# A change to a kernel

A Trainium2 kernel in raw Bass. Each change is traced through the code before it is run; then its result is given, and at the end why.

## The inputs

From the reference program:

~~~python
kernel_name = 'mk_vit_tower_postln_d2_tok_img768_r4_b79022'
~~~

The reference program's inputs, by name, type and shape:

~~~text
x: float32 [32, 3, 96, 96]
L0_tok_W: float32 [768, 192]
L0_tok_b: float32 [192]
L0_tok_positions: float32 [1, 192, 14, 14]
L0_tok_cls_embedding: float32 [1, 1, 192]
L0_attn_qkv_w: float32 [576, 192]
L0_attn_qkv_b: float32 [576]
L0_attn_ln_g: float32 [192]
L0_attn_ln_b: float32 [192]
L0_ffn_ln1_w: float32 [192]
L0_ffn_ln2_w: float32 [192]
L0_ffn_c_attn_w: float32 [576, 192]
L0_ffn_c_proj_w: float32 [192, 192]
L0_ffn_w_g: float32 [8, 192]
L0_ffn_c_fc: float32 [8, 192, 768]
L0_ffn_c_proj_e: float32 [8, 768, 192]
L1_attn_scale: float32 [12]
L1_attn_w_qkv: float32 [576, 192]
L1_attn_w_proj: float32 [192, 192]
L1_attn_b_proj: float32 [192]
L1_ffn_attn_q: float32 [4, 192, 768]
L1_ffn_attn_k: float32 [4, 192, 768]
L1_ffn_attn_v: float32 [4, 192, 768]
L1_ffn_attn_o: float32 [4, 768, 192]
L1_ffn_ffn_wi: float32 [4, 192, 768]
L1_ffn_ffn_wo: float32 [4, 768, 192]
L1_ffn_ln1: float32 [4, 192]
L1_ffn_ln2: float32 [4, 192]
L1_ffn_ln_f: float32 [192]
L1_ffn_rel_emb: float32 [32, 12]
L1_ffn_gate_w: float32 [2, 192, 8]
L1_ffn_moe_w1: float32 [2, 8, 192, 768]
L1_ffn_moe_w2: float32 [2, 8, 768, 192]
~~~

## The kernel

This version passes the check below. Parts that the changes do not touch are left out, as marked.

~~~python
from contextlib import ExitStack
import numpy as np
import concourse.bass as bass
from concourse import mybir
ALU = mybir.AluOpType
ACT = mybir.ActivationFunctionType
AX = mybir.AxisListType
F32 = mybir.dt.float32
BF16 = mybir.dt.bfloat16
I32 = mybir.dt.int32
U32 = mybir.dt.uint32
B, CIN, IMGSZ, PATCH = 32, 3, 96, 16
GRID = IMGSZ // PATCH
NTOK = GRID * GRID + 1
C = 192
KC = C // 2
H = 12
IPG = 3
TG = IPG * NTOK
G = -(-B // IPG)
# ... lines 21 to 24 left out
F = 768
FC = F // 128
E = 8
TOP_K = 2
CAP = TOP_K * T_REAL // E
CAP += CAP % 2
# ... lines 31 to 36 stand in the diff
RSQRT_SEED = 1597463007.0
NEIGH, CAUSAL, DIAG, T5 = 0, 1, 2, 3
NATT = 3 + LAYERS
class Att:
    def __init__(self, a):
        self.a = a
        self.t5 = a >= T5
        self.d = T5_D if self.t5 else SMALL_D
        self.rows = 64 if self.t5 else 32
        self.per_chunk = 128 // self.rows
        self.chunks = H // self.per_chunk
        self.items = self.chunks // 3
        self.proj = a != NEIGH
        self.pe_mask = not self.t5
        self.och = 128 if self.t5 else KC
        self.ochunks = H * self.d // self.och
# ... lines 53 to 64 left out
def ffn_runs(f):
    if f == 0:
        return list(range(E))
    return [-1] + (list(range(E)) if f - 1 in MOE_LAYERS else [])
def is_moe(f):
    return f == 0 or f - 1 in MOE_LAYERS
def att_order(a):
    s = ATTS[a]
    def qkv(g):
        return [[("Q", g, j)] for j in range(s.items)] + [[("K", g, j)] for j in range(s.items)] + \
               [[("V", g, j)] for j in range(s.items)]
    out = []
    if a == 0:
        out += [("TOK", 0), ("TOK", 1)]
    out.append(("A", 0))
    for x in qkv(0):
        out += x
# ... lines 82 to 137 stand in the diff
            key = (st, *step)
            if step[0] in ("TOK", "Q", "K", "V", "OT", "Y", "U"):
                proj[key] = len(proj)
            elif step[0] in ("S", "L", "CNT", "D"):
# ... lines 142 to 159 stand in the diff
R_LNG, R_LNB, R_BPROJ, R_LNF, R_POS, R_TOKB = range(6)
GAIN = {("att", 1): 0, ("ffn", 0): 1}
for _l in range(LAYERS):
    GAIN[("att", T5 + _l)] = 2 + 2 * _l
    GAIN[("ffn", 1 + _l)] = 3 + 2 * _l
NGAIN = 2 + 2 * LAYERS
WG = {0: 0, 2: 1, 4: 2}
QK_SMALL = 4 * 32 * 3
AWB_W = 4 * 2 * QK_SMALL + 2 * C
AWC_W = 2 * 2 * QK_SMALL + 2 * C + 2 * C
AWE_W = 3 * 2 * F
WO_W = FC * C
def tower(nc, patches, tok_w, consts, rows, gains, gates_w, head_scale, bias_src, edge,
          aw_neigh, aw_causal, aw_diag, aw_t5, wo_t5, w1_all, w2_all, out):
    with ExitStack() as ctx:
        def sb(name, shape, dt=F32):
            return ctx.enter_context(nc.sbuf_tensor(name, shape, dt))
        def ps(name, shape):
            return ctx.enter_context(nc.psum_tensor(name, shape, F32))
        def sem(name):
            return ctx.enter_context(nc.semaphore(name))
        x = sb("x", [TG, G, C])
        held = sb("held", [TG, G, C])
        xn = sb("xn", [TG, G, C])
# ... lines 184 to 186 left out
        tokw = sb("tokw", [128, PCH, C])
        const = sb("const", [TG, K_WIDTH])
        row = sb("row", [TG, 6, C])
        gain = sb("gain", [KC, 2, NGAIN])
        gatew = sb("gatew", [KC, 2, 3, E])
        hscale = sb("hscale", [KC, QK_SMALL])
        identb = sb("identb", [TG, TG], BF16)
        maskb = sb("maskb", [TG, 3, 3, TG], BF16)
        relbias = sb("relbias", [TG, H, TG])
        aw = sb("aw", [128, 2, AWE_W])
        wo = sb("wo", [128, 2, WO_W])
        w1 = sb("w1", [KC, FW_RING, 2 * F])
# ... lines 199 to 207 stand in the diff
        hid = sb("hid", [128, 2, FC, 4 * TG])
# ... lines 209 to 219 stand in the diff
        atf = sb("atf", [TG, G, 2])
        gap = sb("gap", [TG, G])
        egap = sb("egap", [TG, G])
        p1 = sb("p1", [TG, G])
        p2 = sb("p2", [TG, G])
        hot1 = sb("hot1", [TG, G, E])
        hot2 = sb("hot2", [TG, G, E])
        both = sb("both", [TG, G, E])
        cnt = sb("cnt", [TG, 2, G, E])
        cw = sb("cw", [TG, G, E])
# ... lines 230 to 233 left out
        ps_pt = ps("ps_pt", [128, 512])
        ps_o = ps("ps_o", [128, 2, 512])
        const_in = sem("const_in")
        patch_in = [sem(f"patch_in{i}") for i in range(PATCH_RING)]
        aw_in = [sem(f"aw_in{i}") for i in range(2)]
# ... lines 239 to 245 stand in the diff
        proj_taken = [sem(f"proj_taken{i}") for i in range(2)]
        score_full = sem("score_full")
        score_taken = [sem(f"score_taken{i}") for i in range(2)]
        shifted = sem("shifted")
        prob_ready = sem("prob_ready")
        pt_full = sem("pt_full")
        pt_taken = sem("pt_taken")
        o_full = sem("o_full")
        o_ready = sem("o_ready")
        gap_ready = sem("gap_ready")
# ... lines 256 to 262 stand in the diff
        band = const[:, K_BAND:K_BAND + TG]
        before_m = const[:, K_BEFORE:K_BEFORE + TG]
        ones_m = const[:, K_ONES:K_ONES + TG]
        iota = const[:, K_IOTA:K_IOTA + G * E].rearrange("p (g e) -> p g e", g=G)
        def aw_part(slot, at, n):
            return aw[:, slot, at:at + 2 * n].rearrange("p (c n) -> p c n", c=2)
        def tokens(g, n=1):
            return slice(g * TG, (g + n) * TG)
        def v_of(a):
            return v64 if ATTS[a].t5 else v16
        def unit(a, g, u):
            return (a * G + g) * 4 + u
        NCONST = 10
        def last_item(table, st):
            return max(n for key, n in table.items() if key[0] == st)
        block = ctx.enter_context(nc.Block())
        @block.sync
        def _(sp):
            for dst, src in ((const[:], consts), (tokw[:], tok_w), (row[:], rows), (gain[:], gains),
                             (gatew[:], gates_w), (hscale[:], head_scale), (relbias[:], bias_src),
                             (xband[KC:KC + 1, 0, 0, :], edge), (xband[KC:KC + 1, 1, 0, :], edge),
                             (onesr[:], consts[0:1, K_ONES:K_ONES + 2])):
                sp.dma_start(dst, src).then_inc(const_in, 16)
            def load_patch(g):
                if g >= PATCH_RING:
                    sp.wait_ge(proj_full, PROJ[(("att", 0), "TOK", g - PATCH_RING)] + 1)
                sp.dma_start(patch[:, g % PATCH_RING, :, :], patches[g]).then_inc(patch_in[g % PATCH_RING], 16)
            def load_aw(a):
                if a >= 2:
                    st = ("att", a - 2)
                    sp.wait_ge(proj_full, last_item(PROJ, st) + 1)
                src = (aw_neigh, aw_causal, aw_diag)[a] if a < T5 else aw_t5[a - T5]
                sp.dma_start(aw[0:src.shape[0], a % 2, 0:src.shape[1]], src).then_inc(aw_in[a % 2], 16)
                if a >= T5:
                    sp.dma_start(wo[:, a % 2, :], wo_t5[a - T5]).then_inc(aw_in[a % 2], 16)
            def load_fw(r):
                s = r % FW_RING
                if r >= FW_RING:
                    f = max(f for f in RUN0 if RUN0[f] <= r - FW_RING)
                    k = r - FW_RING - RUN0[f]
                    sp.wait_ge(score_full, SCORE[(("ffn", f), "D", k, G - 1)] + 1)
                sp.dma_start(w1[:, s, :], w1_all[r]).then_inc(fw_in[s], 16)
                sp.dma_start(w2[:, s, :], w2_all[r]).then_inc(fw_in[s], 16)
            for g in range(PATCH_RING):
                load_patch(g)
            load_aw(0)
            for g in range(PATCH_RING, G):
                load_patch(g)
            load_aw(1)
            for r in range(FW_RING):
                load_fw(r)
            for st in stages():
                if st[0] == "att" and st[1] + 2 < NATT:
                    load_aw(st[1] + 2)
                if st[0] == "ffn":
                    for k in range(len(ffn_runs(st[1]))):
                        if RUN0[st[1]] + k + FW_RING < NRUNS:
# ... lines 320 to 326 stand in the diff
        def _(pe):
            def proj_bank(key):
                n = PROJ[key]
                if n >= 2:
                    pe.wait_ge(proj_taken[n % 2], n // 2)
                return ps_proj[:, n % 2, :]
            def proj_out(key):
                n = PROJ[key]
                pe.wait_ge(proj_taken[n % 2], n // 2 + 1)
            def score_bank(key):
                n = SCORE[key]
                if n >= 2:
                    pe.wait_ge(score_taken[n % 2], n // 2)
# ... lines 340 to 346 stand in the diff
                for c in range(2):
                    last = pe.transpose(ps_turn[0:KC, c * TG:(c + 1) * TG], src[:, g, c * KC:(c + 1) * KC], ident)
                if st == ("att", NEIGH):
                    for c in range(2):
                        last = pe.matmul(ps_turn[0:KC, (2 + c) * TG:(3 + c) * TG], src[:, g, c * KC:(c + 1) * KC],
                                         band, start=True, stop=True)
                last.then_inc(turn_full, 1)
            def att_step(st, step):
                a = st[1]
                s = ATTS[a]
                kind, g = step[0], step[1]
                par = g % 2
                key = (st, *step)
                if kind == "A":
                    turn(st, g)
                elif kind == "TOK":
                    bank = proj_bank(key)
                    pe.wait_ge(patch_in[g % PATCH_RING], 16 * (g // PATCH_RING + 1))
                    for c in range(PCH):
                        last = pe.matmul(bank[0:TG, 0:C], patch[:, g % PATCH_RING, c, :], tokw[:, c, :],
                                         start=(c == 0), stop=(c == PCH - 1))
                    last.then_inc(proj_full, 1)
                elif kind in ("Q", "K"):
                    j = step[2]
                    bank = proj_bank(key)
                    pe.wait_ge(xt_ready, TURNED[(st, "A", g)] + 1)
# ... lines 373 to 378 left out
                    for i in range(3):
                        m = 3 * j + i
                        terms = []
                        for w, banded in parts:
                            for c in range(2):
                                k = KC + 1 if a == NEIGH and c == 0 else KC
                                src = xband[0:k, par, c, :] if banded else xt[0:k, c, tokens(g)]
                                terms.append((w[0:k, c, m * 128:(m + 1) * 128], src))
                        for n, (w, src) in enumerate(terms):
                            last = pe.matmul(bank[:, i * TG:(i + 1) * TG], w, src, start=(n == 0),
                                             stop=(n == len(terms) - 1))
                    last.then_inc(proj_full, 1)
                elif kind == "V":
# ... lines 392 to 394 left out
                    at = (4 if s.t5 or a != NEIGH else 8) * (F if s.t5 else QK_SMALL)
                    w = aw_part(a % 2, at, width)
                    n = width // s.items
                    for c in range(2):
                        k = KC + 1 if a == NEIGH and c == 0 else KC
                        last = pe.matmul(bank[0:TG, 0:n], xt[0:k, c, tokens(g)], w[0:k, c, j * n:(j + 1) * n],
                                         start=(c == 0), stop=(c == 1))
                    last.then_inc(proj_full, 1)
                elif kind == "S":
                    u = step[2]
                    bank = score_bank(key)
                    if u == 0:
                        for what in ("Q", "K", "V"):
                            for j in range(s.items):
# ... lines 409 to 412 left out
                    for i, (c, p) in enumerate(s.heads(u)):
                        last = pe.matmul(bank[0:TG, i * TG:(i + 1) * TG], qt[p:p + s.rows, par, c, :],
                                         kt[p:p + s.rows, par, c, :], start=not s.pe_mask, stop=True,
                                         skip_group_check=True)
                    last.then_inc(score_full, 1)
                elif kind == "PT":
                    u = step[2]
                    n = unit(a, g, u)
                    pe.wait_ge(prob_ready, n + 1)
# ... lines 422 to 428 stand in the diff
                    pe.wait_ge(pt_taken, unit(a, g, u) + 1)
                    if u == 0 and a * G + g:
                        pe.wait_ge(o_ready, a * G + g)
                    v = v_of(a)
# ... lines 433 to 439 stand in the diff
                elif kind == "OT":
                    j = step[2]
                    bank = proj_bank(key)
                    pe.wait_ge(o_ready, a * G + g + 1)
                    n = s.ochunks // s.items
                    for i in range(n):
                        m = j * n + i
                        last = pe.transpose(bank[0:s.och, i * TG:(i + 1) * TG],
                                            o[:, par, m * s.och:(m + 1) * s.och], ident)
                    last.then_inc(proj_full, 1)
                elif kind == "Y":
                    bank = proj_bank(key)
                    for j in range(s.items):
                        proj_out((st, "OT", g, j))
                    if s.t5:
                        w = wo[:, a % 2, :].rearrange("p (c n) -> p c n", c=FC)
                    else:
                        w = aw_part(a % 2, 4 * QK_SMALL + 2 * C, C)
                    for c in range(s.ochunks):
                        last = pe.matmul(bank[0:TG, 0:C], ot[0:s.och, par, c, :], w[0:s.och, c, :],
                                         start=(c == 0), stop=(c == s.ochunks - 1))
                    last.then_inc(proj_full, 1)
            def ffn_step(st, step):
                f = st[1]
                kind = step[0]
# ... lines 465 to 467 left out
                elif kind == "L":
                    g = step[1]
                    bank = score_bank(key)
                    pe.wait_ge(xt_ready, TURNED[(st, "A", g)] + 1)
                    for c in range(2):
                        last = pe.matmul(bank[0:TG, 0:E], xt[0:KC, c, tokens(g)], gatew[:, c, WG[f], :],
                                         start=(c == 0), stop=(c == 1))
                    last.then_inc(score_full, 1)
                elif kind == "CNT":
# ... lines 477 to 479 left out
                    pe.matmul(bank[0:TG, 0:G * E], before_m, rhs, start=True, stop=True)
                    pe.matmul(bank[0:TG, G * E:2 * G * E], ones_m, rhs, start=True, stop=True).then_inc(score_full, 1)
                elif kind == "U":
                    _, k, b, m = step
                    r = RUN0[f] + k
                    slot = r % FW_RING
                    bank = proj_bank(key)
                    if m == 0 and b == 0:
                        pe.wait_ge(fw_in[slot], 32 * (r // FW_RING + 1))
                        if k == 0:
                            pe.wait_ge(xt_ready, TURNED[(st, "A", G - 1)] + 1)
                    g0, n = BLOCKS[b]
                    w = w1[:, slot, :].rearrange("p (c n) -> p c n", c=2)
                    for c in range(2):
                        last = pe.matmul(bank[:, 0:n * TG], w[:, c, m * 128:(m + 1) * 128], xt[0:KC, c, tokens(g0, n)],
                                         start=(c == 0), stop=(c == 1))
                    last.then_inc(proj_full, 1)
                elif kind == "D":
                    _, k, g = step
                    r = RUN0[f] + k
                    slot = r % FW_RING
                    bank = score_bank(key)
                    b = min(g // 4, 2)
                    if g == BLOCKS[b][0]:
                        for m in range(FC - 2, FC):
                            proj_out((st, "U", k, b, m))
                    at = (g - BLOCKS[b][0]) * TG
                    w = w2[:, slot, :].rearrange("p (c n) -> p c n", c=FC)
                    for m in range(FC):
                        last = pe.matmul(bank[0:TG, 0:C], hid[:, (3 * r + b) % 2, m, at:at + TG], w[:, m, :],
                                         start=(m == 0), stop=(m == FC - 1))
                    last.then_inc(score_full, 1)
            pe.wait_ge(const_in, 16 * NCONST)
            pe.wait_ge(setup_done, 1)
# ... lines 514 to 523 left out
        def _(act):
# ... lines 525 to 528 left out
            def turned(st, g):
                n = TURNED[(st, "A", g)]
                act.wait_ge(turn_full, n + 1)
                if st in GAIN:
                    for c in range(2):
                        last = act.activation(xt[0:KC, c, tokens(g)], ps_turn[0:KC, c * TG:(c + 1) * TG], ACT.Copy,
                                              scale=gain[:, c, GAIN[st]:GAIN[st] + 1])
                else:
                    last = act.activation(xt[0:KC, :, tokens(g)],
                                          ps_turn[0:KC, 0:2 * TG].rearrange("p (c n) -> p c n", c=2), ACT.Copy)
                    if st == ("att", NEIGH):
                        last = act.activation(xband[0:KC, g % 2, :, :],
                                              ps_turn[0:KC, 2 * TG:4 * TG].rearrange("p (c n) -> p c n", c=2), ACT.Copy)
                last.then_inc(xt_ready, 1)
            act.wait_ge(const_in, 16 * NCONST)
            act.wait_ge(setup_done, 1)
            gates = 0
            for st in stages():
                for step in order(st):
                    kind = step[0]
                    key = (st, *step)
                    if kind == "A":
                        turned(st, step[1])
                    elif kind in ("Q", "K"):
                        bank, taken = take_proj(key)
                        j = step[2]
# ... lines 555 to 569 stand in the diff
                        act.activation(probt[:, u % 2, :, :], ps_pt[0:TG, 0:3 * TG].rearrange("p (c n) -> p c n", c=3),
                                       ACT.Copy).then_inc(pt_taken, 1)
                    elif kind == "OT":
                        bank, taken = take_proj(key)
                        _, g, j = step
                        s = ATTS[st[1]]
                        n = s.ochunks // s.items
                        act.activation(ot[0:s.och, g % 2, j * n:(j + 1) * n, :],
                                       bank[0:s.och, 0:n * TG].rearrange("p (c n) -> p c n", c=n),
                                       ACT.Copy).then_inc(taken, 1)
                    elif kind == "GATE":
                        gates += 1
                        act.wait_ge(gap_ready, gates)
                        act.activation(egap[:], gap[:], ACT.Exp).then_inc(egap_ready, 1)
                    elif kind == "U":
                        bank, taken = take_proj(key)
                        _, k, b, m = step
                        r = RUN0[st[1]] + k
# ... lines 588 to 593 stand in the diff
            def link(ins):
                steps[0] += 1
                ins.then_inc(dve_step, 1)
                dve.wait_ge(dve_step, steps[0])
# ... lines 598 to 626 stand in the diff
                return ps_proj[:, n % 2, :], proj_taken[n % 2], n // 2 + 1
            def take_score(key):
                n = SCORE[key]
                dve.wait_ge(score_full, n + 1)
                return ps_score[:, n % 2, :], score_taken[n % 2], n // 2 + 1
            def softmax_shift(st, step, t5_units):
# ... lines 633 to 639 stand in the diff
                link(dve.tensor_reduce(negmax[:], scores, AX.X, ALU.max, negate=True))
                ins = dve.tensor_tensor(dst, scores, negmax[:].unsqueeze(2).to_broadcast([TG, 3, TG]), ALU.add)
                if ATTS[a].t5:
                    tell(ins, shifted, unit(a - T5, g, u) + 1)
                else:
                    tell(ins, taken, value)
            def divide(a, g):
# ... lines 647 to 649 left out
                view = ps_o[0:TG, :, 0:n].rearrange("p b (h d) -> p b h d", h=6)
                link(dve.reciprocal(rden[:].rearrange("p (b h) -> p b h", b=2), view[:, :, :, s.d]))
                for b in range(2):
                    ins = dve.tensor_tensor(
                        o[:, g % 2, b * 6 * s.d:(b + 1) * 6 * s.d].rearrange("p (h d) -> p h d", h=6),
                        view[:, b, :, 0:s.d],
                        rden[:, 6 * b:6 * b + 6].unsqueeze(2).to_broadcast([TG, 6, s.d]), ALU.mult)
# ... lines 657 to 675 stand in the diff
                for i in range(3):
                    link(dve.tensor_copy(maskb[:, a, i, :], const[:, at:at + TG]))
            link(dve.tensor_tensor(relbias[:], relbias[:],
                                   const[:, K_BLOCK:K_BLOCK + TG].unsqueeze(1).to_broadcast([TG, H, TG]), ALU.add))
            link(dve.memset(v64[:], 1.0))
# ... lines 681 to 687 stand in the diff
                k = KC + 1 if a == NEIGH else KC
                if a == NEIGH:
                    s = float(SMALL_D) ** -0.5
                    link(dve.tensor_scalar(aw[0:k, 0, 0:n], aw[0:k, 0, 0:n], 1.2 * s, None, ALU.mult))
                    ins = dve.tensor_scalar(aw[0:k, 0, n:2 * n], aw[0:k, 0, n:2 * n], -0.2 * s, None, ALU.mult)
                elif a == CAUSAL:
                    ins = dve.tensor_scalar(aw[0:k, 1, 0:n], aw[0:k, 1, 0:n], float(SMALL_D) ** -0.5, None, ALU.mult)
                else:
                    w = aw_part(0, 0, QK_SMALL)[0:k]
                    ins = dve.tensor_tensor(w, w, hscale[:].unsqueeze(1).to_broadcast([k, 2, QK_SMALL]), ALU.mult)
                tell(ins, aw_scaled, a + 1)
            gates = 0
            for st in stages():
                if st[0] == "att" and st[1] < T5:
                    scale_weights(st[1])
                for step in order(st):
                    kind = step[0]
                    key = (st, *step)
                    if kind == "TOK":
# ... lines 707 to 722 stand in the diff
                    elif kind == "PV" and step[2] == 3:
# ... lines 724 to 749 stand in the diff
                        tell(dve.tensor_copy(logit[:, g, :], bank[0:TG, 0:E]), taken, value)
                        link(dve.max(best[:, g, :], logit[:, g, :]))
                        link(dve.max_index(best_at[:, g, :], best[:, g, :], logit[:, g, :]))
                        if g == G - 1:
                            link(dve.tensor_copy(atf[:], best_at[:, :, 0:2]))
                            for k, hot in enumerate((hot1, hot2)):
                                link(dve.tensor_tensor(hot[:], iota, atf[:, :, k:k + 1].to_broadcast([TG, G, E]),
                                                       ALU.is_equal))
                            if st[1] == 0:
                                tell(dve.tensor_tensor(both[:], hot1[:], hot2[:], ALU.add), hot_ready, 1)
                    elif kind == "CNT":
                        bank, taken, value = take_score(key)
                        tell(dve.tensor_copy(cnt[:].rearrange("p a g e -> p (a g e)"), bank[0:TG, 0:2 * G * E]),
                             taken, value)
# ... lines 764 to 766 left out
                    elif kind == "GATE":
# ... lines 768 to 776 left out
                        if st[1] == 0:
                            link(dve.scalar_tensor_tensor(
                                out=cw[:].rearrange("p g e -> p (g e)"),
                                in0=cnt[:, 0, :, :].rearrange("p g e -> p (g e)"), scalar=float(CAP),
                                in1=cw[:].rearrange("p g e -> p (g e)"), op0=ALU.is_lt, op1=ALU.mult))
                    elif kind == "D":
                        _, k, g = step
                        f = st[1]
                        runs = ffn_runs(f)
                        bank, taken, value = take_score(key)
                        e = runs[k]
                        if e < 0:
                            ins = dve.tensor_tensor(x[:, g, :], bank[0:TG, 0:C], x[:, g, :], ALU.add)
                        else:
                            ins = dve.scalar_tensor_tensor(out=x[:, g, :], in0=bank[0:TG, 0:C],
                                                           scalar=cw[:, g, e:e + 1], in1=x[:, g, :], op0=ALU.mult,
# ... lines 793 to 799 stand in the diff
    z = np.zeros((G * IPG, NTOK, PD), np.float32)
    p = x.reshape(B, CIN, GRID, PATCH, GRID, PATCH).transpose(0, 2, 4, 1, 3, 5).reshape(B, GRID * GRID, PD)
    z[:B, 1:] = p
    patches = z.reshape(G, TG, PCH, 128).transpose(0, 3, 2, 1)
# ... lines 804 to 837 left out
    hs = np.broadcast_to(np.repeat(f["L1_attn_scale"], 32)[None], (KC, QK_SMALL))
# ... lines 839 to 896 left out
~~~

## The check

Each version is built for the chip and then run in the instruction-level simulator with its race detector on. The run must end, and the outputs must be finite and agree with the reference within bounds. A version can fail by a data race, a semaphore race, a deadlock, NaN or inf, wrong values, a read of memory that it has not written, or a refusal by the build. The simulator fills memory that was never written with NaN and refuses most reads of bytes that still belong to an earlier tile.

## Change 1, to the kernel above

~~~diff
--- before.py
+++ after.py
@@ -31,6 +31,7 @@
 LAYERS = 4
 MOE_LAYERS = (1, 3)
 NEG = -1.0e30
+LN_EPS, RMS_EPS = 1e-5, 1e-6
 SMALL_D = C // H
 T5_D = 64
 BLOCKS = [(0, 4), (4, 4), (8, 3)]
@@ -82,56 +83,92 @@
     if a == 0:
         out.append(("TOK", 2))
     out.append(("A", 1))
-    for g in range(G):
-        fill = []
-        if s.proj and g >= 1:
-            fill += [[("OT", g - 1, j)] for j in range(s.items)]
-        if g + 1 < G:
-            fill += qkv(g + 1)
-        if a == 0 and g + 3 < G:
-            fill.append([("TOK", g + 3)])
-        if s.proj and g >= 1:
-            fill.append([("Y", g - 1)])
-        if g + 2 < G:
-            fill.append([("A", g + 2)])
-        main = [[("S", g, 0), ("S", g, 1)], [("PT", g, 0)], [("S", g, 2)], [("PV", g, 0), ("PT", g, 1)],
-                [("S", g, 3)], [("PV", g, 1), ("PT", g, 2)], [("PV", g, 2)], [("PT", g, 3)], [("PV", g, 3)]]
-        gaps = [0, 2, 4, 6, 7]
-        n, k = len(fill), 0
-        for i, m in enumerate(main):
-            out += m
-            if i in gaps:
-                upto = n * (gaps.index(i) + 1) // len(gaps)
-                for x in fill[k:upto]:
-                    out += x
-                k = upto
-    if s.proj:
-        out += [("OT", G - 1, j) for j in range(s.items)] + [("Y", G - 1)]
+    units = 4 * G
+    for n in range(units + 3):
+        g, u = divmod(n, 4)
+        if u == 0:
+            fill = []
+            if s.proj and 2 <= g:
+                fill += [[("OT", g - 2, j)] for j in range(s.items)]
+            if a == 0 and g + 3 < G:
+                fill.append([("TOK", g + 3)])
+            more = qkv(g + 1) if g + 1 < G else []
+            fill += more[:len(more) // 2]
+            if s.proj and 2 <= g:
+                fill.append([("Y", g - 2)])
+            fill += more[len(more) // 2:]
+            if a in (NEIGH, DIAG) and g >= 3:
+                fill.append([("N2", g - 3)])
+            if g + 2 < G:
+                fill.append([("A", g + 2)])
+            count, given, gap = len(fill), 0, 0
+        steps = []
+        if n < units:
+            steps.append([("S", g, u)])
+        if 1 <= n <= units:
+            steps.append([("E", (n - 1) // 4, (n - 1) % 4)])
+        if 2 <= n < units + 2:
+            steps.append([("PT", (n - 2) // 4, (n - 2) % 4)])
+        if 3 <= n:
+            steps.append([("PV", (n - 3) // 4, (n - 3) % 4)])
+        gaps = 4 * len(steps)
+        for x in steps:
+            out += x
+            if x[0][0] == "E":
+                continue
+            gap += 1
+            upto = -(-count * gap // 12)
+            for y in fill[given:upto]:
+                out += y
+            given = max(given, min(upto, count))
+        if u == 3:
+            for y in fill[given:]:
+                out += y
+            given = count
+    for y in fill[given:]:
+        out += y
+    last = [G - 2, G - 1] if s.proj else []
+    if s.proj and ("Y", G - 2) in out:
+        last = [G - 1]
+    for g in last:
+        out += [("OT", g, j) for j in range(s.items)] + [("Y", g)]
+    if a in (NEIGH, DIAG):
+        out += [("N2", g) for g in range(G) if ("N2", g) not in out]
     return out
 def ffn_order(f):
     out = []
-    for g in range(G):
-        out.append(("A", g))
-        if is_moe(f):
-            out.append(("L", g))
-    if f == 0:
-        out.append(("CNT",))
-    if is_moe(f):
-        out.append(("GATE",))
     runs = ffn_runs(f)
-    blocks = [(k, b) for k in range(len(runs)) for b in range(len(BLOCKS))]
     before = []
-    for k, b in blocks:
-        for m in range(FC):
-            out.append(("U", k, b, m))
-            if m and before:
-                out.append(before.pop(0))
-        before = [("D", k, g) for g in range(BLOCKS[b][0], sum(BLOCKS[b]))]
-    return out + before
+    for k in range(len(runs)):
+        for b, (g0, n) in enumerate(BLOCKS):
+            if k == 0 and not (f == 0 and b == 2):
+                for g in range(g0, g0 + n):
+                    out.append(("A", g))
+                    if f == 0:
+                        out.append(("L", g))
+            if f == 0 and (k, b) == (0, 1):
+                out += [("U", k, b, m) for m in range(FC)]
+                for g in range(BLOCKS[2][0], G):
+                    out += [("A", g), ("L", g)]
+                out += [("CNT",), ("GATE",)] + before
+                before = [("D", k, g) for g in range(g0, g0 + n)]
+                continue
+            for m in range(FC):
+                out.append(("U", k, b, m))
+                if m and before:
+                    out.append(before.pop(0))
+            out += before
+            before = [("D", k, g) for g in range(g0, g0 + n)]
+            if f and is_moe(f) and (k, b) == (0, 2):
+                out += [("L", g) for g in range(G)] + [("GATE",)]
+    out += before
+    if f == LAYERS:
+        out += [("N2", g) for g in range(G)]
+    return out
 def order(stage):
     return att_order(stage[1]) if stage[0] == "att" else ffn_order(stage[1])
 def numbered():
-    proj, score, turned, ready = {}, {}, {}, {}
+    proj, score, turned, ready, norms = {}, {}, {}, {}, {}
     every = stages()
     for st, after in zip(every, every[1:] + [None]):
         for step in order(st):
@@ -142,18 +179,19 @@
                 score[key] = len(score)
             elif step[0] == "A":
                 turned[key] = len(turned)
-            if step[0] == "TOK":
-                ready[(st, step[1])] = len(ready)
-            elif after and (step[0] == "Y" or (st == ("att", NEIGH) and step[0] == "PV" and step[2] == 3)
-                            or (step[0] == "D" and step[1] == len(ffn_runs(st[1])) - 1)):
-                ready[(after, step[2] if step[0] == "D" else step[1])] = len(ready)
-    return proj, score, turned, ready
-PROJ, SCORE, TURNED, READY = numbered()
+            if step[0] in ("TOK", "Y", "N2") or (st == ("att", NEIGH) and step[0] == "PV" and step[2] == 3) \
+                    or (step[0] == "D" and step[1] == len(ffn_runs(st[1])) - 1):
+                g = step[2] if step[0] == "D" else step[1]
+                norms[(st, step[0], g)] = len(norms)
+                ready[(st if step[0] == "TOK" else after, g)] = len(norms) - 1
+    return proj, score, turned, ready, norms
+PROJ, SCORE, TURNED, READY, NORMS = numbered()
+NORM_RING = 6
 RUN0 = {0: 0}
 for _f in range(LAYERS):
     RUN0[_f + 1] = RUN0[_f] + len(ffn_runs(_f))
 NRUNS = RUN0[LAYERS] + len(ffn_runs(LAYERS))
-FW_RING = 3
+FW_RING = 2
 PATCH_RING = 3
 K_IDENT, K_BAND, K_BLOCK, K_CAUSAL, K_DIAG, K_BEFORE, K_ONES, K_IOTA = [TG * i for i in range(8)]
 K_WIDTH = 7 * TG + G * E
@@ -199,9 +237,9 @@
         w2 = sb("w2", [128, FW_RING, FC * C])
         qt = sb("qt", [128, 2, 6, TG])
         kt = sb("kt", [128, 2, 6, TG])
-        v64 = sb("v64", [TG, 2, H, T5_D + 1])
-        v16 = sb("v16", [TG, 2, H, SMALL_D + 1])
-        prob = sb("prob", [TG, 2, 3, TG])
+        v64 = sb("v64", [TG, 3, H, T5_D + 1])
+        v16 = sb("v16", [TG, 3, H, SMALL_D + 1])
+        prob = sb("prob", [TG, 3, 3, TG])
         probt = sb("probt", [TG, 2, 3, TG])
         o = sb("o", [TG, 2, F])
         ot = sb("ot", [128, 2, 6, TG])
@@ -209,11 +247,11 @@
         negmax = sb("negmax", [TG, 3])
         rden = sb("rden", [TG, H])
         stat = sb("stat", [TG, 6])
-        mv = sb("mv", [TG, 2])
-        var = sb("var", [TG, 1])
-        rs = sb("rs", [TG, 1])
-        tmp = sb("tmp", [TG, 1])
-        wide = sb("wide", [TG, C])
+        mv = sb("mv", [TG, NORM_RING, 2])
+        var = sb("var", [TG, NORM_RING])
+        rs = sb("rs", [TG, NORM_RING])
+        tmp = sb("tmp", [TG, 2])
+        wide = sb("wide", [TG, NORM_RING, C])
         logit = sb("logit", [TG, G, E])
         best = sb("best", [TG, G, 8])
         best_at = sb("best_at", [TG, G, 8], U32)
@@ -239,7 +277,9 @@
         fw_in = [sem(f"fw_in{i}") for i in range(FW_RING)]
         setup_done = sem("setup_done")
         aw_scaled = sem("aw_scaled")
-        xn_ready = sem("xn_ready")
+        stats_ready = sem("stats_ready")
+        norm_done = sem("norm_done")
+        pool_step = sem("pool_step")
         turn_full = sem("turn_full")
         xt_ready = sem("xt_ready")
         proj_full = sem("proj_full")
@@ -256,7 +296,6 @@
         egap_ready = sem("egap_ready")
         hot_ready = sem("hot_ready")
         gate_ready = sem("gate_ready")
-        out_ready = sem("out_ready")
         out_done = sem("out_done")
         dve_step = sem("dve_step")
         ident = const[:, K_IDENT:K_IDENT + TG]
@@ -320,7 +359,7 @@
                             load_fw(RUN0[st[1]] + k + FW_RING)
             for g in range(G):
                 n = min(TG, T_REAL - g * TG)
-                sp.wait_ge(out_ready, g + 1)
+                sp.wait_ge(norm_done, READY[(None, g)] + 1)
                 sp.dma_start(out[g * TG:g * TG + n, :], xn[0:n, g, :]).then_inc(out_done, 16)
             sp.wait_ge(out_done, 16 * G)
         @block.tensor
@@ -340,7 +379,7 @@
                 return ps_score[:, n % 2, :]
             def turn(st, g):
                 n = TURNED[(st, "A", g)]
-                pe.wait_ge(xn_ready, READY[(st, g)] + 1)
+                pe.wait_ge(norm_done, READY[(st, g)] + 1)
                 if n:
                     pe.wait_ge(xt_ready, n)
                 src = x if st == ("att", DIAG) else xn
@@ -422,7 +461,7 @@
                     if n:
                         pe.wait_ge(pt_taken, n)
                     for i in range(3):
-                        last = pe.transpose(ps_pt[0:TG, i * TG:(i + 1) * TG], prob[:, u % 2, i, :], ident)
+                        last = pe.transpose(ps_pt[0:TG, i * TG:(i + 1) * TG], prob[:, n % 3, i, :], ident)
                     last.then_inc(pt_full, 1)
                 elif kind == "PV":
                     u = step[2]
@@ -433,7 +472,7 @@
                     for i, (c, p) in enumerate(s.heads(u)):
                         h = s.head(c, p)
                         at = (h % 6) * (s.d + 1)
-                        last = pe.matmul(ps_o[0:TG, h // 6, at:at + s.d + 1], probt[:, u % 2, i, :], v[:, par, h, :],
+                        last = pe.matmul(ps_o[0:TG, h // 6, at:at + s.d + 1], probt[:, u % 2, i, :], v[:, (a * G + g) % 3, h, :],
                                          start=True, stop=True, skip_group_check=True)
                     if u == 3:
                         last.then_inc(o_full, 1)
@@ -555,15 +594,15 @@
                         dst = qt if kind == "Q" else kt
                         act.activation(dst[:, step[1] % 2, 3 * j:3 * j + 3, :],
                                        bank[:, 0:3 * TG].rearrange("p (c n) -> p c n", c=3), ACT.Copy).then_inc(taken, 1)
-                    elif kind == "S":
+                    elif kind == "E":
                         _, g, u = step
                         a = st[1]
-                        n = SCORE[key]
+                        n = SCORE[(st, "S", g, u)]
                         if ATTS[a].t5:
                             act.wait_ge(shifted, unit(a - T5, g, u) + 1)
                         else:
                             act.wait_ge(score_taken[n % 2], n // 2 + 1)
-                        act.activation(prob[:, u % 2, :, :], prob[:, u % 2, :, :], ACT.Exp).then_inc(prob_ready, 1)
+                        act.activation(prob[:, unit(a, g, u) % 3, :, :], prob[:, unit(a, g, u) % 3, :, :], ACT.Exp).then_inc(prob_ready, 1)
                     elif kind == "PT":
                         _, g, u = step
                         act.wait_ge(pt_full, unit(st[1], g, u) + 1)
@@ -588,6 +627,54 @@
                         n = BLOCKS[b][1] * TG
                         func = ACT.Relu if ffn_runs(st[1])[k] < 0 else ACT.Gelu
                         act.activation(hid[:, (3 * r + b) % 2, m, 0:n], bank[:, 0:n], func).then_inc(taken, 1)
+        @block.gpsimd
+        def _(pool):
+            steps = [0]
+            def link(ins):
+                steps[0] += 1
+                ins.then_inc(pool_step, 1)
+                pool.wait_ge(pool_step, steps[0])
+            pool.wait_ge(const_in, 16 * NCONST)
+            pool.wait_ge(setup_done, 1)
+            for (st, kind, g), n in NORMS.items():
+                m = n % NORM_RING
+                v, r, t = var[:, m:m + 1], rs[:, m:m + 1], tmp[:, 0:1]
+                pool.wait_ge(stats_ready, n + 1)
+                for _ in range(3):
+                    link(pool.tensor_tensor(t, r, r, ALU.mult))
+                    link(pool.tensor_tensor(t, t, v, ALU.mult))
+                    link(pool.tensor_scalar(t, t, -0.5, 1.5, ALU.mult, ALU.add))
+                    link(pool.tensor_tensor(r, r, t, ALU.mult))
+                mean, xg, xng = mv[:, m, 0:1], x[:, g, :], xn[:, g, :]
+                def centred(dst, src):
+                    return pool.tensor_scalar(dst, src, mean, r, ALU.subtract, ALU.mult)
+                def scaled(dst, src):
+                    return pool.tensor_scalar(dst, src, r, None, ALU.mult)
+                if kind == "TOK":
+                    link(centred(xng, xg))
+                    link(pool.tensor_tensor(xng, xng, row[:, R_LNG, :], ALU.mult))
+                    last = pool.tensor_tensor(xng, xng, row[:, R_LNB, :], ALU.add)
+                elif kind == "N2":
+                    if st == ("att", NEIGH):
+                        last = centred(xng, xg)
+                    elif st == ("att", DIAG):
+                        last = scaled(xng, xg)
+                    else:
+                        last = centred(xng, held[:, g, :])
+                elif st in (("att", NEIGH), ("att", DIAG)):
+                    link(centred(xg, wide[:, m, :]))
+                    last = pool.tensor_copy(held[:, g, :], xg)
+                elif st == ("ffn", 0):
+                    last = centred(xg, wide[:, m, :])
+                elif st == ("att", CAUSAL):
+                    last = centred(xng, xg)
+                elif st == ("ffn", LAYERS):
+                    link(scaled(xng, xg))
+                    link(pool.tensor_tensor(xng, xng, row[:, R_LNF, :], ALU.mult))
+                    last = pool.tensor_tensor(held[:, g, :], held[:, g, :], xng, ALU.add)
+                else:
+                    last = scaled(xng, xg)
+                last.then_inc(norm_done, 1)
         @block.vector
         def _(dve):
             steps = [0]
@@ -598,29 +685,25 @@
             def tell(ins, which, value):
                 ins.then_inc(which, 1)
                 dve.wait_ge(which, value)
-            def stats(src):
+            def start_norm(key, src, rms, eps):
+                n = NORMS[key]
+                m = n % NORM_RING
+                if rms is None:
+                    rms = False
                 link(dve.bn_stats(stat[:], src))
-                link(dve.bn_aggr(mv[:], stat[:]))
-            def rsqrt(eps):
-                link(dve.tensor_scalar(var[:], var[:], eps, None, ALU.add))
-                link(dve.tensor_scalar(rs[:].bitcast(I32), var[:].bitcast(I32), -0.5, RSQRT_SEED, ALU.mult, ALU.add))
-                for _ in range(3):
-                    link(dve.tensor_tensor(tmp[:], rs[:], rs[:], ALU.mult))
-                    link(dve.scalar_tensor_tensor(out=tmp[:], in0=tmp[:], scalar=-0.5, in1=var[:], op0=ALU.mult,
-                                                  op1=ALU.mult))
-                    link(dve.scalar_tensor_tensor(out=rs[:], in0=tmp[:], scalar=1.5, in1=rs[:], op0=ALU.add,
-                                                  op1=ALU.mult))
-            def layer_norm(dst, src, eps=1e-5):
-                stats(src)
-                link(dve.tensor_copy(var[:], mv[:, 1:2]))
-                rsqrt(eps)
-                return dve.tensor_scalar(dst, src, mv[:, 0:1], rs[:], ALU.subtract, ALU.mult)
-            def rms_norm(dst, src, eps=1e-6):
-                stats(src)
-                link(dve.scalar_tensor_tensor(out=var[:], in0=mv[:, 0:1], scalar=mv[:, 0:1], in1=mv[:, 1:2],
-                                              op0=ALU.mult, op1=ALU.add))
-                rsqrt(eps)
-                return dve.tensor_scalar(dst, src, rs[:], None, ALU.mult)
+                link(dve.bn_aggr(mv[:, m, :], stat[:]))
+                v, r = var[:, m:m + 1], rs[:, m:m + 1]
+                if rms:
+                    link(dve.scalar_tensor_tensor(out=mv[:, m, 1:2], in0=mv[:, m, 0:1], scalar=mv[:, m, 0:1],
+                                                  in1=mv[:, m, 1:2], op0=ALU.mult, op1=ALU.add))
+                link(dve.tensor_scalar(v, mv[:, m, 1:2], eps, None, ALU.add))
+                tell(dve.tensor_scalar(r.bitcast(I32), v.bitcast(I32), -0.5, RSQRT_SEED, ALU.mult, ALU.add),
+                     stats_ready, n + 1)
+            def norm_slot(key):
+                n = NORMS[key]
+                if n >= NORM_RING:
+                    dve.wait_ge(norm_done, n - NORM_RING + 1)
+                return n % NORM_RING
             def take_proj(key):
                 n = PROJ[key]
                 dve.wait_ge(proj_full, n + 1)
@@ -633,7 +716,7 @@
                 a, (_, g, u) = st[1], step
                 bank, taken, value = take_score((st, *step))
                 scores = bank[0:TG, 0:3 * TG].rearrange("p (h k) -> p h k", h=3)
-                dst = prob[:, u % 2, :, :]
+                dst = prob[:, unit(a, g, u) % 3, :, :]
                 if ATTS[a].t5:
                     tell(dve.tensor_tensor(dst, scores, relbias[:, 3 * u:3 * u + 3, :], ALU.add), taken, value)
                     scores = dst
@@ -657,19 +740,6 @@
                     if b == 0:
                         link(ins)
                 tell(ins, o_ready, a * G + g + 1)
-            def turn_number(st, g):
-                return READY[(st, g)] + 1
-            def after_ffn(f, g):
-                if f == 0:
-                    link(dve.tensor_tensor(wide[:], held[:, g, :], x[:, g, :], ALU.add))
-                    tell(layer_norm(x[:, g, :], wide[:]), xn_ready, turn_number(("att", DIAG), g))
-                elif f < LAYERS:
-                    tell(rms_norm(xn[:, g, :], x[:, g, :]), xn_ready, turn_number(("att", T5 + f), g))
-                else:
-                    link(rms_norm(wide[:], x[:, g, :]))
-                    link(dve.tensor_tensor(wide[:], wide[:], row[:, R_LNF, :], ALU.mult))
-                    link(dve.tensor_tensor(wide[:], wide[:], held[:, g, :], ALU.add))
-                    tell(layer_norm(xn[:, g, :], wide[:]), out_ready, g + 1)
             dve.wait_ge(const_in, 16 * NCONST)
             link(dve.tensor_copy(identb[:], ident))
             for a, at in enumerate((K_BLOCK, K_CAUSAL, K_DIAG)):
@@ -681,7 +751,7 @@
             link(dve.memset(v16[:], 1.0))
             link(dve.memset(xt[KC:KC + 1, 0, :], 1.0))
             link(dve.tensor_tensor(row[:, R_POS, :], row[:, R_POS, :], row[:, R_TOKB, :], ALU.add))
-            tell(dve.memset(tmp[:], 0.0), setup_done, 1)
+            tell(dve.memset(rden[:], 0.0), setup_done, 1)
             def scale_weights(a):
                 dve.wait_ge(aw_in[a % 2], 16 * (a // 2 + 1))
                 n = 2 * QK_SMALL
@@ -707,16 +777,14 @@
                         g = step[1]
                         bank, taken, value = take_proj(key)
                         tell(dve.tensor_tensor(x[:, g, :], bank[0:TG, 0:C], row[:, R_POS, :], ALU.add), taken, value)
-                        link(layer_norm(xn[:, g, :], x[:, g, :]))
-                        link(dve.tensor_tensor(xn[:, g, :], xn[:, g, :], row[:, R_LNG, :], ALU.mult))
-                        tell(dve.tensor_tensor(xn[:, g, :], xn[:, g, :], row[:, R_LNB, :], ALU.add),
-                             xn_ready, turn_number(st, g))
+                        norm_slot((st, "TOK", g))
+                        start_norm((st, "TOK", g), x[:, g, :], False, LN_EPS)
                     elif kind == "V":
                         _, g, j = step
                         bank, taken, value = take_proj(key)
                         s = ATTS[st[1]]
                         hs = H // s.items
-                        tell(dve.tensor_copy(v_of(st[1])[:, g % 2, j * hs:(j + 1) * hs, 0:s.d],
+                        tell(dve.tensor_copy(v_of(st[1])[:, (st[1] * G + g) % 3, j * hs:(j + 1) * hs, 0:s.d],
                                              bank[0:TG, 0:hs * s.d].rearrange("p (h d) -> p h d", h=hs)), taken, value)
                     elif kind == "S":
                         softmax_shift(st, step, 0)
@@ -724,26 +792,30 @@
                         g = step[1]
                         divide(st[1], g)
                         if st[1] == NEIGH:
-                            link(dve.tensor_tensor(wide[:], o[:, g % 2, 0:C], x[:, g, :], ALU.add))
-                            link(layer_norm(x[:, g, :], wide[:]))
-                            link(dve.tensor_copy(held[:, g, :], x[:, g, :]))
-                            tell(layer_norm(xn[:, g, :], x[:, g, :]), xn_ready, turn_number(("att", CAUSAL), g))
+                            m = norm_slot((st, "PV", g))
+                            link(dve.tensor_tensor(wide[:, m, :], o[:, g % 2, 0:C], x[:, g, :], ALU.add))
+                            start_norm((st, "PV", g), wide[:, m, :], False, LN_EPS)
                     elif kind == "Y":
                         g, a = step[1], st[1]
                         bank, taken, value = take_proj(key)
                         y = bank[0:TG, 0:C]
+                        m = norm_slot((st, "Y", g))
                         if a == DIAG:
-                            tell(dve.scalar_tensor_tensor(out=wide[:], in0=x[:, g, :], scalar=2.0, in1=y, op0=ALU.mult,
-                                                          op1=ALU.add), taken, value)
-                            link(dve.tensor_tensor(wide[:], wide[:], row[:, R_BPROJ, :], ALU.add))
-                            link(layer_norm(x[:, g, :], wide[:]))
-                            link(dve.tensor_copy(held[:, g, :], x[:, g, :]))
-                            tell(rms_norm(xn[:, g, :], x[:, g, :]), xn_ready, turn_number(("att", T5), g))
+                            tell(dve.scalar_tensor_tensor(out=wide[:, m, :], in0=x[:, g, :], scalar=2.0, in1=y,
+                                                          op0=ALU.mult, op1=ALU.add), taken, value)
+                            link(dve.tensor_tensor(wide[:, m, :], wide[:, m, :], row[:, R_BPROJ, :], ALU.add))
+                            start_norm((st, "Y", g), wide[:, m, :], False, LN_EPS)
                         else:
                             tell(dve.tensor_tensor(x[:, g, :], y, x[:, g, :], ALU.add), taken, value)
-                            norm = layer_norm if a == CAUSAL else rms_norm
-                            f = 0 if a == CAUSAL else a - T5 + 1
-                            tell(norm(xn[:, g, :], x[:, g, :]), xn_ready, turn_number(("ffn", f), g))
+                            start_norm((st, "Y", g), x[:, g, :], a >= T5, RMS_EPS if a >= T5 else LN_EPS)
+                    elif kind == "N2":
+                        g = step[1]
+                        before = "PV" if st == ("att", NEIGH) else "Y" if st[0] == "att" else "D"
+                        dve.wait_ge(norm_done, NORMS[(st, before, g)] + 1)
+                        norm_slot((st, "N2", g))
+                        rms = st == ("att", DIAG)
+                        src = held[:, g, :] if st[0] == "ffn" else x[:, g, :]
+                        start_norm((st, "N2", g), src, rms, RMS_EPS if rms else LN_EPS)
                     elif kind == "L":
                         g = step[1]
                         bank, taken, value = take_score(key)
@@ -793,7 +865,12 @@
                                                            op1=ALU.add)
                         tell(ins, taken, value)
                         if k == len(runs) - 1:
-                            after_ffn(f, g)
+                            m = norm_slot((st, "D", g))
+                            if f == 0:
+                                link(dve.tensor_tensor(wide[:, m, :], held[:, g, :], x[:, g, :], ALU.add))
+                                start_norm((st, "D", g), wide[:, m, :], False, LN_EPS)
+                            else:
+                                start_norm((st, "D", g), x[:, g, :], True, RMS_EPS)
 def lay_out(inp):
     f = {k: np.asarray(v) for k, v in inp.items()}
     x = f["x"]
~~~

### Trace

1. The diff, in order.
 - Constants: adds `LN_EPS, RMS_EPS`.
 - `att_order`: a 3-deep pipeline S(n), E(n-1), PT(n-2), PV(n-3); OT/Y lag two groups; N2 added for NEIGH and DIAG.
 - `ffn_order`: A and L moved into the block loop; N2 added for `f == LAYERS`.
 - `numbered`: adds `NORMS`; READY becomes an index into it. `NORM_RING = 6`, `FW_RING` 3 to 2.
 - Buffers: v64, v16, prob get 3 slots; mv, var, rs, wide get 6; tmp gets 2 columns.
 - Semaphores: xn_ready and out_ready go; stats_ready, norm_done, pool_step arrive.
 - sync and tensor: wait norm_done; prob index `n % 3`, v index `(a * G + g) % 3`.
 - scalar: Exp moves to E. gpsimd: a new block finishes the norms.
 - vector: `start_norm`, `norm_slot`, N2; the setup memset goes to rden.

2. Space. G = 11, C = 192, TG = 111. Growth per partition: v64 3120 bytes, v16 816, prob 1332, wide 3840, small tiles under 100: about 9.2 KB. The weight ring gives back 1536*4 + 1152*4 = 10752 bytes. The total falls, so space closes.

3. prob, 3 slots. DVE writes `prob[:, unit(a, g, u) % 3]` after `score_full` of S(n). The last reader of that slot is transpose PT(n-3). PE emits PT(n-3) in iteration n-1, before S(n), and the Trainium skill (TensorE page) states that MATMULs start and complete in program order. A transpose is a matmul there, so score_full covers it. Exp(n-3) is covered by the PT wait on prob_ready. For n = 3: PT(0) in iteration 2, S(3) in iteration 3. Closed.

4. probt keeps `u % 2`. Within an iteration PE does PT(m), then PV(m-1); PV(m-2) came one iteration earlier. ACT writes probt after pt_full of PT(m), so PV(m-2) is done. Closed by `act.wait_ge(pt_full, ...)`.

5. v, 3 slots. V(g+1) goes out in fill g and lands in the slot of g-2, whose last reader PV(g-2,3) is iteration 4(g-2)+6 = 4g-2, before iteration 4g. DVE's copy waits for proj_full of V(g+1), issued later by PE. Closed. qt and kt: Q(g+1) overwrites the slot of g-1, last read by S(g-1,3) at iteration 4g-1. Closed.

6. o and ot. Divide(g) runs in iteration 4g+6 and reuses the slot of g-2; OT(g-2) sits in fill g, flushed by the end of iteration 4g+3. PV(g,3), which raises o_full, follows it on PE. The wait itself is in divide's left-out lines. ot: OT(g) in fill g+2 follows Y(g-2) in fill g. OT(g-2) needs `o_ready` from PV(g-2,3), iteration 4g-2. The order closes.

7. Attention tail. Iterations 44 to 46 have g = 11: the fill holds OT(9), Y(9), N2(8). Then `last = [G - 1]` gives OT(10), Y(10), and the closing list gives N2(9), N2(10). Every N2(g) follows its Y or PV. Closed.

8. Norm handoff. Does DVE overwrite mv or wide while gpsimd still reads? `norm_slot` waits `norm_done >= n - 6 + 1`, which covers the finish of norm n-6. gpsimd waits `stats_ready, n + 1`, and its order is NORMS order, the same as DVE's. N2 on DVE waits for norm_done of the PV, Y or D norm before reading x or held. tmp is written by gpsimd's first product before any read. All operands are in SBUF, legal for that engine. Within one norm, each dependent gpsimd operation is linked through pool_step. Closed.

9. READY. For NEIGH the entry `(after, g)` is set by PV, then overwritten by the later N2; PE's turn then waits for xn from N2. DIAG and the last ffn behave alike. Closed.

10. Reordered ffn and the waits in it. `ffn_order(0)`, first pass k=0, b=0: A(0), L(0), ..., A(3), L(3), then `for m in range(FC): out.append(("U", k, b, m))`. So U(0,0,0) precedes A(4) to A(10). PE's U branch is printed and not in the diff:
 `if m == 0 and b == 0:` ... `if k == 0: pe.wait_ge(xt_ready, TURNED[(st, "A", G - 1)] + 1)`.
 Question: can xt_ready reach that value before PE goes on?

11. Count. TURNED is numbered along the order: NEIGH takes 0 to 10 and CAUSAL 11 to 21, if those are the two attention stages ahead of ffn 0. Then A(ffn 0, g) is 22+g and the wait value is 33. PE has turned only A(0) to A(3), so ACT's `turned` can raise xt_ready to 26 at most. ACT's next turn is A(4), which needs `act.wait_ge(turn_full, n + 1)` = 27, and turn_full is raised only by PE's `turn`, queued behind the waiting U. No other printed instruction increments xt_ready. Whatever the stage order, the deficit is 7 turns.

12. Could anything release PE? ACT reaches U(0,0,0) next and waits on proj_full for a matmul PE has not issued. DVE finishes L(3) and moves toward L(4), whose score_full also comes from PE. gpsimd has no part in turns. The old order put all eleven A steps before the first U, so this wait was met then. The same shape recurs in ffn 1 to 4, where block 0 has A(0..3) only.

13. Remaining places. hid slot `(3r + b) % 2`: D of block j-2 is emitted in full before block j's U, also in the (0,1) special case, where block 0's D steps follow GATE. FW_RING = 2: load_fw(r) waits for the last D of run r-2, which is earlier in order, and adds no cycle. The rden memset only carries setup_done. PE has no E or N2 branch in `att_step`; nothing there needs one. ffn_step's opening lines and PE's stage loop are left out, but the U branch that decides is printed.

14. Weighing. Attention stages 0 and 1 show no unordered access in the traced rings. The first fault is the wait of U(0,0,0) on all eleven turns, certain on every schedule because PE waits for its own later transposes. The forecast is a deadlock in ffn 0, with PE waiting on xt_ready, ACT on proj_full and DVE on score_full.

Verdict before the run: it deadlocks (chance of passing: 2 in 100).

### Result

The version deadlocked.

~~~text
DeadlockException: Deadlock detected!
simulate(): machine quiescent with 67 timeline(s) still parked — deadlock:
  core 0 I-13416: parked on SemWait { wait: SyncWait { sync_type: semaphore, id: 115, ant_name: Some("proj_full"), wait_mode: sem_ge_imm, wait_value: Some(100), wait_reg: None }, receive_overhead_ns: 8 }
  core 0 I-17425: parked on SemWait { wait: SyncWait { sync_type: semaphore, id: 110, ant_name: Some("stats_ready"), wait_mode: sem_ge_imm, wait_value: Some(45), wait_reg: None }, receive_overhead_ns: 35 }
[cut]
~~~

## Trying a fix

Steps 10 and 11 found it. 99 projections precede ffn 0 and 44 norms likewise, if CAUSAL comes second, so `proj_full` 100 is U(0,0,0) and `stats_ready` 45 the first D norm. The repair must wait only for block b's turns.

~~~diff
--- before.py
+++ after.py
@@ -526,7 +526,7 @@
                     if m == 0 and b == 0:
                         pe.wait_ge(fw_in[slot], 32 * (r // FW_RING + 1))
-                        if k == 0:
-                            pe.wait_ge(xt_ready, TURNED[(st, "A", G - 1)] + 1)
                     g0, n = BLOCKS[b]
+                    if m == 0 and k == 0:
+                        pe.wait_ge(xt_ready, TURNED[(st, "A", g0 + n - 1)] + 1)
                     w = w1[:, slot, :].rearrange("p (c n) -> p c n", c=2)
                     for c in range(2):
~~~

Each block's first U in run 0 now waits for turns 3, 7 or 10, all emitted before it, including the special place of A(8) to A(10) in ffn 0. Later runs come after these waits. No space changes. The hid slots, the two-slot weight ring and the norm handoff order close on paper, but no stage from ffn 0 onward has run to its end in this version, so a hidden race or a left-out line is the remaining risk. Chance of passing: 80 in 100.

The patched version passed the check.

The pass confirms the cause and shows no second fault behind it. The patch cures the fault: each block in the `k == 0` run waits for the last turn of its own groups. It takes back no part of the change. The same line serves ffn 1 to 4, so no other place needs mending. The patched version was not run on a chip.

## Why change 1 failed

The rule comes from the code: one queue runs in order and cannot pass a wait that only its own later work can meet. The old `ffn_order` put all eleven A steps ahead of the first U, which protected this line. A chip would hang too (not run); the Trainium skill's page on debugging hangs lists unsatisfiable semaphore waits as a cause.

The trace in hindsight. The trace's forecast was right, by the true cause. Steps 10 and 11 decided it: wait value 33 against 26 reachable, 7 turns short, recounted and correct.

Step 12 is false where it says "gpsimd has no part in turns": `turn` waits on `norm_done`, which gpsimd raises. For ffn 0 those are norms 33 to 43, already finished, so the conclusion stands.

Step 14's list of waiters leaves out gpsimd on `stats_ready`. Step 11's condition on the left-out stage list agrees with both numbers of the message, which fit NEIGH, CAUSAL, then ffn 0. Step 6 rested partly on divide's left-out lines; step 13 named left-out lines in `ffn_step`.

To carry over. When a change interleaves steps that used to run as one whole phase, recheck each unchanged wait that counts the phase's steps: no increment it needs may depend, directly or through another queue, on work behind it on the waiting queue.
